# A change to a kernel

A Trainium2 kernel in raw Bass. Each change is traced through the code before it is run; then its result is given, and at the end why.

## The inputs

From the reference program:

~~~python
kernel_name = 'mk_lm_tower_d1_tok_ids768_r4_19dda6'
~~~

The reference program's inputs, by name, type and shape:

~~~text
x: int32 [8, 256]
L0_tok_embed_table: float32 [12565, 64]
L0_tok_proj_up: float32 [192, 64]
L0_attn_Wq: float32 [192, 192]
L0_attn_bq: float32 [192]
L0_attn_Wk: float32 [192, 192]
L0_attn_bk: float32 [192]
L0_attn_Wv: float32 [192, 192]
L0_attn_bv: float32 [192]
L0_ffn_Wg: float32 [192, 4]
L0_ffn_bg: float32 [4]
L0_ffn_We: float32 [4, 192, 4]
L0_ffn_be: float32 [4, 4]
L0_ffn_W1: float32 [4, 4, 192, 768]
L0_ffn_b1: float32 [4, 4, 768]
L0_ffn_W2: float32 [4, 4, 768, 192]
L0_ffn_b2: float32 [4, 4, 192]
L0_ffn_Wp: float32 [192, 192]
L0_ffn_bp: float32 [192]
L0_ffn_gamma: float32 [192]
L0_ffn_beta: float32 [192]
~~~

## The kernel

This version passes the check below. Parts that the changes do not touch are left out, as marked.

~~~python
from contextlib import ExitStack
import numpy as np
import concourse.bass as bass
from concourse import mybir
F32 = mybir.dt.float32
F16 = mybir.dt.float16
BF16 = mybir.dt.bfloat16
I32 = mybir.dt.int32
U32 = mybir.dt.uint32
ALU = mybir.AluOpType
ACT = mybir.ActivationFunctionType
AX = mybir.AxisListType
P = 128
EPS = 1e-5
def at_least(eng, sem, count):
    if isinstance(count, int) and count <= 0:
        return
    eng.wait_ge(sem, count)
def lm_tower(nc, x, table, proj, Wq, bq, Wk, bk, Wv, bv, Wg, bg, We, be, W1, b1, W2, b2, Wp, bp, gamma, beta, out):
    B, S = x.shape
    VOCAB, RANK = table.shape
    D = proj.shape[0]
    G, E = We.shape[0], We.shape[2]
    H = W1.shape[3]
    NT = B * S // P
    TOKENS = NT * P
# ... lines 27 to 32 stand in the diff
    C = 1 + G
    SLOTS = 4
    ROUNDS = -(-(K * TOKENS // P + EX - 1) // SLOTS)
# ... lines 36 to 38 left out
    EARLY = (B - 2) * CB
    FULL = K * TOKENS // P // SLOTS
    assert (CB, RANK, K) == (2, 64, 2) and HC * P == H and S == CB * P
# ... lines 42 to 44 left out
    with ExitStack() as ctx:
        def sb(name, shape, dt=F32):
            return ctx.enter_context(nc.sbuf_tensor(name, shape, dt))
        def sem(name):
            return ctx.enter_context(nc.semaphore(name))
        diff = sb("diff", [P, P])
        ident = sb("ident", [P, P])
        before = sb("before", [P, P], BF16)
# ... lines 53 to 59 left out
        carry = sb("carry", [P, EX, NT])
        row_id = sb("row_id", [P, K, NT])
        dump = sb("dump", [P, ROUNDS, SLOTS])
# ... lines 63 to 73 stand in the diff
        Wp_m = sb("Wp_m", [P, D])
        Wp_r = sb("Wp_r", [DR + EX + 1, D])
        b2_s = sb("b2_s", [EX, D])
        b2T_m = sb("b2T_m", [P, EX])
        b2T_r = sb("b2T_r", [DR, EX])
        b2p = sb("b2p", [EX, D])
# ... lines 80 to 97 stand in the diff
        stats = sb("stats", [P, 2, CB, 6])
        mv = sb("mv", [P, 3, CB, 2])
        ve = sb("ve", [P, 3, CB])
        sd = sb("sd", [P, 3, CB])
        rs = sb("rs", [P, 3, CB])
        tn = sb("tn", [P, 3, CB])
        lg = sb("lg", [P, NT * C, 4])
        runs_known, steps_known, pos_step = (sem(n) for n in ("runs_known", "steps_known", "pos_step"))
        hot_own = sem("hot_own")
        lg_read, experts_counted, experts_mm, tokens_known = (sem(n) for n in (
# ... lines 108 to 121 left out
        both = sb("both", [P, NT, EX], BF16)
# ... lines 123 to 159 left out
        xs_r = [sb(f"xs_r{u}", [DR + 1, P]) for u in range(2)]
        W1_m = [sb(f"W1_m{u}", [P, H]) for u in range(SLOTS)]
        W1_r = [sb(f"W1_r{u}", [DR + 1, H]) for u in range(SLOTS)]
# ... lines 163 to 165 left out
        ys = sb("ys", [P, K, NT, D])
        room = ys[:, 0, :, :].rearrange("p i d -> p (i d)").bitcast(F16)
        hot_lane = room[:, 0:K * NT * P].rearrange("p (m l) -> p m l", l=P)
        hot_tile = room[:, K * NT * P:K * NT * (P + ST)].rearrange("p (m t) -> p m t", t=ST)
        mixT_m = sb("mixT_m", [P, 2, P])
# ... lines 171 to 193 stand in the diff
        ps_tot = pX[1][:, 0:NT * EX].rearrange("p (i e) -> p i e", e=EX)
        ps_inv = pY[0][:, 0:ST]
        ps_expert_row = pY[1][0:1, 0:P]
        ps_experts = pY[1][0:1, 0:STP]
# ... lines 198 to 217 stand in the diff
        lg_ready, lg_exp = sem("lg_ready"), sem("lg_exp")
        picked, counted = sem("picked"), sem("counted")
        hot, hot_t, inv_mm, routed, pool_done, slots_known, ends_known, experts_known, proj_twice = (sem(n) for n in (
            "hot", "hot_t", "inv_mm", "routed", "pool_done", "slots_known", "ends_known", "experts_known", "proj_twice"))
        resid = sem("resid")
        token_copied, dest_copied, pool_passed = sem("token_copied"), sem("dest_copied"), sem("pool_passed")
        tok_in = [sem(f"tok_in{u}") for u in range(SLOTS)]
        w_in = [sem(f"w_in{u}") for u in range(SLOTS)]
        sent = [sem(f"sent{u}") for u in range(SLOTS)]
        xs_mm, xs_ev, up_mm, gelu_done, down_mm, y_ev = (sem(n) for n in (
            "xs_mm", "xs_ev", "up_mm", "gelu_done", "down_mm", "y_ev"))
        moe_done = sem("moe_done")
        ys_in = [sem(f"ys_in{b}") for b in range(B)]
        y1w, mix_done, mixT_mm, mixT_ev, proj_mm, fin_done, fin_out = (sem(n) for n in (
            "y1w", "mix_done", "mixT_mm", "mixT_ev", "proj_mm", "fin_done", "fin_out"))
        var3, sd3, root_step, norm3, z_done, gam_done = (sem(n) for n in (
            "var3", "sd3", "root_step", "norm3", "z_done", "gam_done"))
        W1_e = W1.rearrange("g e d h -> (g e) d h")
        b1_e = b1.rearrange("g e h -> (g e) h")
        W2_e = W2.rearrange("g e (p j) d -> (g e) p (j d)", j=HC)
# ... lines 238 to 246 stand in the diff
        block = ctx.enter_context(nc.Block())
        @block.sync
        def _(sp):
            with nc.allow_non_contiguous_dma(reason="small weights and ids"):
                sp.dma_start(ids[:, :].rearrange("p (b c) -> p b c", c=CB),
# ... lines 252 to 259 stand in the diff
                sp.dma_start(gate_m[:, 1:C, :], we[0:P]).then_inc(gate_in, 16)
                sp.dma_start(gate_r[:, 1:C, :], we[P:D]).then_inc(gate_in, 16)
                sp.dma_start(gate_b[:, 0, :], bg.partition_broadcast(P)).then_inc(gate_in, 16)
                sp.dma_start(gate_b[:, 1:C, :], be.partition_broadcast(P)).then_inc(gate_in, 16)
                sp.dma_start(b2_s[:, :], b2.rearrange("g e d -> (g e) d")).then_inc(b2_in, 16)
                sp.dma_start(Wp_m[:, :], Wp[0:P, :]).then_inc(b2_in, 16)
                sp.dma_start(Wp_r[0:DR, :], Wp[P:D, :]).then_inc(b2_in, 16)
                sp.dma_start(Wp_r[DR + EX:DR + EX + 1, :], bp.rearrange("(a d) -> a d", a=1)).then_inc(tail_in, 16)
                sp.dma_start(gam[:, :], gamma.partition_broadcast(P)).then_inc(tail_in, 16)
                sp.dma_start(bet[:, :], beta.partition_broadcast(P)).then_inc(tail_in, 16)
# ... lines 270 to 276 stand in the diff
                e = sp.value_load(expert[0:1, bass.ds(t, 1)], min_val=0, max_val=EX - 1)
                sp.dma_start(W1_m[u][:, :], W1_e[bass.ds(e, 1), 0:P, :].rearrange("a d h -> (a d) h")).then_inc(w_in[u], 16)
                sp.dma_start(W1_r[u][0:DR, :], W1_e[bass.ds(e, 1), P:D, :].rearrange("a d h -> (a d) h")).then_inc(w_in[u], 16)
                sp.dma_start(W1_r[u][DR:DR + 1, :], b1_e[bass.ds(e, 1), :]).then_inc(w_in[u], 16)
# ... lines 281 to 310 left out
            for b in range(B):
                sp.wait_ge(fin_done, b + 1)
                sp.dma_start(out_b[b], fin[:, CB * b:CB * b + CB, :]).then_inc(fin_out, 16)
            sp.wait_ge(fin_out, 16 * B)
        @block.gpsimd
        def _(pool):
# ... lines 317 to 320 left out
            for i in range(NT):
                pool.indirect_dma_start(emb[:, i, :], None, table, bass.IndirectOffsetOnAxis(
                    ap=ids[:, i:i + 1].bitcast(U32), axis=0)).then_inc(gathered[i // CB], 16)
# ... lines 324 to 330 left out
            pool.wait_ge(tail_in, 48)
            pool.wait_ge(x2_done, B)
            pool.tensor_tensor(h2[:, :, :], h2[:, :, :], bet[:, :].unsqueeze(1).to_broadcast([P, NT, D]),
                               ALU.add).then_inc(resid, 1)
# ... lines 335 to 354 left out
            pool.tensor_scalar(expert_f[:, :], expert_f[:, :], float(EX - 1), None, ALU.min).then_inc(experts_counted, 1)
            pool.wait_ge(steps_known, 1)
            rows = row_id[:, :, :].rearrange("p k i -> p (k i)")
            for m in range(OWN, K * NT):
                pool.tensor_scalar(hot_tile[:, m, :], lane[:, 0:ST], step_of[:, m:m + 1], rows[:, m:m + 1],
                                   ALU.is_equal, ALU.mult).then_inc(hot_t, 1)
            pool.wait_ge(tokens_known, 1)
            pool.wait_ge(x2_out, 16 * B)
# ... lines 363 to 396 left out
            for b in range(B):
                tiles = slice(CB * b, CB * b + CB)
                pool.wait_ge(gam_done, b + 1)
                pool.tensor_tensor(fin[:, tiles, :], fin[:, tiles, :], h2[:, tiles, :], ALU.add).then_inc(fin_done, 1)
        @block.scalar
        def _(act):
            def copy(dst, src, s=None):
                ins = nc.scalar.activation(dst, src, ACT.Copy)
                if s is not None:
                    ins.then_inc(s, 1)
            loads = [0]
            def load_table(function):
                loads[0] += 1
                nc.scalar.activation(idle[:, loads[0]:loads[0] + 1], idle[:, 0:1], function)
# ... lines 411 to 491 stand in the diff
            def body(t, u):
                v = u % 2
                act.wait_ge(up_mm, t + 1)
                at_least(act, down_mm, t - 1)
                nc.scalar.activation(hT[v][:, :], pA[v][:, 0:H], ACT.Gelu).then_inc(gelu_done, 1)
# ... lines 497 to 507 left out
            def scaled(i):
                act.wait_ge(ys_in[i // CB], 16)
                nc.scalar.activation(ys[:, 0, i, :], ys[:, 0, i, :], ACT.Copy, scale=wk[:, 0, i:i + 1]).then_inc(y1w, 1)
# ... lines 511 to 523 left out
            for b in range(B):
                act.wait_ge(var3, b + 1)
                nc.scalar.activation(sd[:, 2, :], ve[:, 2, :], ACT.Sqrt).then_inc(sd3, 1)
# ... lines 527 to 532 left out
                for c in range(CB):
                    nc.scalar.activation(fin[:, CB * b + c, :], ps_y[b % 3][c], ACT.Identity, bias=nm[:, c:c + 1],
                                         scale=rs[:, 2, c:c + 1]).then_inc(z_done, 1)
# ... lines 536 to 538 left out
        def _(dve):
            made = [0]
            def link(ins):
                made[0] += 1
                ins.then_inc(dve_done, 1)
                dve.wait_ge(dve_done, made[0])
            nc.vector.memset(ones[:, :], 1.0)
            nc.vector.memset(carry[:, :, :], 1.0)
            nc.vector.memset(unit[:, :], 1.0)
# ... lines 548 to 554 stand in the diff
            dve.wait_ge(proj_in, 16)
            nc.vector.tensor_copy(proj_s[:, :, 1, :], proj_s[:, :, 0, :]).then_inc(proj_twice, 1)
            nc.vector.tensor_scalar(before[:, :], diff[:, :], 0.0, -1.0, ALU.is_gt, ALU.add).then_inc(masks, 1)
            dve.wait_ge(consts, 2)
            nc.vector.tensor_scalar(step_i[:, 1:2], step_i[:, 0:1], 2, None, ALU.arith_shift_right)
            link(nc.vector.tensor_scalar(step_i[:, 2:3], step_i[:, 0:1], SLOTS - 1, None, ALU.bitwise_and))
            link(nc.vector.tensor_copy(step_f[:, :], step_i[:, 1:3]))
# ... lines 562 to 567 stand in the diff
                link(nc.vector.tensor_tensor(tn[:, n, :], rs[:, n, :], ve[:, n, :], ALU.mult))
                return nc.vector.tensor_tensor(tn[:, n, :], tn[:, n, :], sd[:, n, :], ALU.add)
            def rsqrt(n, ready, root, count):
                root_input(n, ready)
                dve.wait_ge(root, count)
                link(nc.vector.reciprocal(rs[:, n, :], sd[:, n, :]))
                link(newton(n))
                link(nc.vector.reciprocal(rs[:, n, :], tn[:, n, :]))
            V = nc.vector
            def probabilities(lo, hi, n):
                rows = slice(C * lo, C * hi)
                N = C * (hi - lo)
                lg_v = lg[:, rows, :].rearrange("p (i c) e -> p i (c e)", c=C)
                dve.wait_ge(logits, hi // CB)
                V.tensor_tensor(lg_v, ps_lg[:, 4 * C * lo:4 * C * hi].rearrange("p (i n) -> p i n", n=4 * C),
                                gate_b[:, :, :].rearrange("p c e -> p (c e)").unsqueeze(1).to_broadcast([P, hi - lo, 4 * C]),
                                ALU.add).then_inc(lg_read, 1)
                dve.wait_ge(lg_read, n)
                link(V.tensor_reduce(r4[:, rows], lg[:, rows, :], AX.X, ALU.max))
                V.tensor_tensor(lx[:, rows, :], lg[:, rows, :], r4[:, rows].unsqueeze(2).to_broadcast([P, N, 4]),
                                ALU.subtract).then_inc(lg_ready, 1)
# ... lines 589 to 593 left out
            def top(chosen, best, prob, n, keys, kbest):
# ... lines 595 to 598 left out
                return V.tensor_tensor(chosen, keys, kbest.unsqueeze(2).to_broadcast([P, n, 4]), ALU.is_equal)
            def pick(lo, hi):
                rows, tiles, n = slice(C * lo, C * hi), slice(lo, hi), hi - lo
                link(top(first_v[:, rows, :], pmax_v[:, rows], pr_v[:, rows, :], C * n, key[:, rows, :], kmax[:, rows]))
                link(V.scalar_tensor_tensor(out=pg2[:, tiles, :], in0=first[:, tiles, 0, :], scalar=-4.0,
                                            in1=pr[:, tiles, 0, :], op0=ALU.mult, op1=ALU.add))
                link(top(second[:, tiles, :], gmax2[:, tiles], pg2[:, tiles, :], n, key[:, 0:n, :], kmax[:, 0:n]))
                for k, group in enumerate((first[:, tiles, 0, :], second[:, tiles, :])):
                    ins = V.tensor_tensor(sel[:, k, tiles, :].rearrange("p i (g e) -> p i g e", g=G),
                                          group.unsqueeze(3).to_broadcast([P, n, G, E]), first[:, tiles, 1:C, :], ALU.mult)
                link(ins)
# ... lines 610 to 648 stand in the diff
            pick(EARLY, NT).then_inc(picked, 1)
            dve.wait_ge(counted, 1)
            link(V.tensor_copy(total[:, :, :], ps_tot.rearrange("p i e -> p e i")))
            link(V.tensor_tensor_scan(upto[:, :, :].rearrange("p e i -> p (e i)"),
                                      carry[:, :, :].rearrange("p e i -> p (e i)"),
                                      total[:, :, :].rearrange("p e i -> p (e i)"), 0.0, ALU.mult, ALU.add))
            link(V.tensor_scalar(count_i[:, 0, :], upto[:, :, NT - 1], float(P - 1), None, ALU.add))
            link(V.tensor_scalar(count_i[:, 1, :], count_i[:, 0, :], 7, None, ALU.arith_shift_right))
            link(V.tensor_copy(tiles_e[:, :], count_i[:, 1, :]))
            link(V.tensor_tensor_scan(end_e[:, :], unit[:, :], tiles_e[:, :], 0.0, ALU.mult, ALU.add))
            link(V.tensor_tensor(base_e[:, :], end_e[:, :], tiles_e[:, :], ALU.subtract))
            V.tensor_scalar(base_e[:, :], base_e[:, :], float(P), None, ALU.mult).then_inc(ends_known, 1)
# ... lines 661 to 676 left out
            rows = row_id[:, :, :].rearrange("p k i -> p (k i)")
# ... lines 678 to 681 left out
            V.tensor_tensor(beyond[:, :, :], slot_p[:, 0, :].unsqueeze(1).to_broadcast(pairs),
                            run_end[:, :].unsqueeze(2).to_broadcast(pairs), ALU.is_ge).then_inc(pos_step, 1)
            hot_lanes(range(0, 1))
            dve.wait_ge(pos_step, 1)
            V.tensor_tensor(beyond[:, :, :], beyond[:, :, :], run_step[:, :].unsqueeze(2).to_broadcast(pairs),
                            ALU.mult).then_inc(pos_step, 1)
            hot_lanes(range(1, 2))
            dve.wait_ge(pos_step, 2)
            V.tensor_reduce(moved[:, :], beyond[:, :, :].rearrange("p k m -> p m k"), AX.X, ALU.add).then_inc(pos_step, 1)
            hot_lanes(range(2, 3))
            dve.wait_ge(pos_step, 3)
            V.scalar_tensor_tensor(out=step_of[:, :], in0=slot_p[:, 0, :], scalar=float(SLOTS), in1=moved[:, :],
                                   op0=ALU.mult, op1=ALU.add).then_inc(steps_known, 1)
# ... lines 695 to 697 left out
            for q in range(0, OWN, HALF):
                ms = slice(q, q + HALF)
                V.tensor_tensor(hot_tile[:, ms, :], lane[:, 0:ST].unsqueeze(1).to_broadcast([P, HALF, ST]),
                                step_of[:, ms].unsqueeze(2).to_broadcast([P, HALF, ST]), ALU.is_equal).then_inc(hot_own, 1)
                hot_lanes(range(4 + q, 5 + q))
                dve.wait_ge(hot_own, 2 * q // HALF + 1)
                V.tensor_tensor(hot_tile[:, ms, :], hot_tile[:, ms, :],
                                rows[:, ms].unsqueeze(2).to_broadcast([P, HALF, ST]), ALU.mult).then_inc(hot_own, 1)
# ... lines 706 to 727 left out
            def turned(t, v):
                dve.wait_ge(xs_mm, t + 1)
                at_least(dve, up_mm, t - 1)
                V.tensor_copy(xs_m[v][:, :], pX[v][:, 0:P])
                V.tensor_copy(xs_r[v][:, :], pX[v][0:DR + 1, P:2 * P]).then_inc(xs_ev, 1)
            turned(0, 0)
            turned(1, 1)
            def body(t, u, i):
# ... lines 736 to 739 left out
                V.tensor_copy(yo[u][:, :], pY[v][:, 0:D]).then_inc(y_ev, 1)
# ... lines 741 to 751 left out
            def times_gamma(b):
                dve.wait_ge(z_done, CB * b + CB)
                tiles = slice(CB * b, CB * b + CB)
                V.tensor_tensor(fin[:, tiles, :], fin[:, tiles, :], gam[:, :].unsqueeze(1).to_broadcast([P, CB, D]),
                                ALU.mult).then_inc(gam_done, 1)
            def mix(i):
                dve.wait_ge(y1w, i + 1)
                V.scalar_tensor_tensor(out=mixw[:, i, 0:D], in0=ys[:, 1, i, :], scalar=wk[:, 1, i:i + 1],
                                       in1=ys[:, 0, i, :], op0=ALU.mult, op1=ALU.add).then_inc(mix_done, 1)
            for i in range(2 * CB):
                mix(i)
            for b in range(B):
                for c in range(CB):
                    dve.wait_ge(proj_mm, CB * b + c + 1)
                    ins = V.bn_stats(stats[:, 0, c, :], ps_y[b % 3][c])
                link(ins)
                for c in range(CB):
                    ins = V.bn_aggr(mv[:, 2, c, :], stats[:, 0, c, :])
# ... lines 770 to 774 left out
                V.reciprocal(rs[:, 2, :], sd[:, 2, :]).then_inc(root_step, 1)
# ... lines 776 to 782 left out
                V.reciprocal(rs[:, 2, :], tn[:, 2, :]).then_inc(root_step, 1)
                dve.wait_ge(root_step, 3 * b + 3)
                V.scalar_tensor_tensor(out=nm[:, :], in0=mv[:, 2, :, 0], scalar=-1.0, in1=rs[:, 2, :],
                                       op0=ALU.mult, op1=ALU.mult).then_inc(norm3, 1)
            times_gamma(B - 1)
        @block.tensor
        def _(pe):
            def two(out_ap, m_l, m_r, r_l, r_r):
                pe.matmul(out_ap, m_l, r_l, start=True, stop=False)
                return pe.matmul(out_ap, m_r, r_r, start=False, stop=True)
            pe.wait_ge(masks, 2)
            half = ident[0:D // 2, 0:D // 2]
            pe.wait_ge(proj_twice, 1)
# ... lines 796 to 836 stand in the diff
                    mm.then_inc(x2T_mm, 1)
# ... lines 838 to 899 stand in the diff
                pe.wait_ge(hot, m + 1)
                if m < OWN:
                    pe.wait_ge(hot_own, 2 * (m // (OWN // 2)) + 2)
                at_least(pe, hot_t, m + 1 - OWN)
                mm = pe.matmul(ps_inv, hot_lane[:, m, :], hot_tile[:, m, :], start=(m == 0), stop=(m == K * NT - 1))
            mm.then_inc(inv_mm, 1)
            def turn(t, u, loads):
                v = u % 2
                pe.wait_ge(tok_in[u], loads)
                at_least(pe, xs_ev, t - 1)
                pe.transpose(pX[v][:, 0:P], xg[u][:, 0:P], ident[:, :])
                pe.transpose(pX[v][0:DR + 1, P:2 * P], xg[u][:, P:D1], ident[:, :]).then_inc(xs_mm, 1)
            def up(t, u, loads):
# ... lines 913 to 916 left out
                for j in range(HC):
                    mm = two(pA[v][:, j * P:(j + 1) * P], W1_m[u][:, j::HC], W1_r[u][:, j::HC], xs_m[v][:, :], xs_r[v][:, :])
                mm.then_inc(up_mm, 1)
            def down(t, u):
# ... lines 921 to 923 left out
                for j in range(HC):
                    mm = pe.matmul(pY[v][:, 0:D], hT[v][:, j * P:(j + 1) * P], W2_s[u][:, j, :],
                                   start=(j == 0), stop=(j == HC - 1))
                mm.then_inc(down_mm, 1)
# ... lines 928 to 982 left out
~~~

## The check

Each version is built for the chip and then run in the instruction-level simulator with its race detector on. The run must end, and the outputs must be finite and agree with the reference within bounds. A version can fail by a data race, a semaphore race, a deadlock, NaN or inf, wrong values, a read of memory that it has not written, or a refusal by the build. The simulator fills memory that was never written with NaN and refuses most reads of bytes that still belong to an earlier tile.

## Change 1, to the kernel above

~~~diff
--- before.py
+++ after.py
@@ -27,6 +27,7 @@
     CB = S // P
     DR = D - P
     D1 = D + 1
+    R1 = RANK + 1
     EX = G * E
     K = 2
     HC = H // P
@@ -63,11 +64,15 @@
         ids = sb("ids", [P, NT], I32)
         proj_s = sb("proj_s", [D // 2, 2, 2, RANK])
         projT = sb("projT", [P, D])
-        qkv = sb("qkv", [D // 2, 3, 2, D1])
-        AT_m = sb("AT_m", [P, D1])
-        AT_r = sb("AT_r", [DR + 1, D1])
-        WvT_m = sb("WvT_m", [P, D])
-        WvT_r = sb("WvT_r", [DR + 1, D])
+        PcT = sb("PcT", [P, D])
+        Pc = sb("Pc", [D // 2, 2, RANK])
+        pmean = sb("pmean", [P, 8])
+        mean_w = sb("mean_w", [D // 2, D // 2])
+        vkq = sb("vkq", [D // 2, 3, 2, D1])
+        vkqT = sb("vkqT", [D // 2, 3, 2, D])
+        kq = sb("kq", [D // 2, 2, 2, R1])
+        M1T = sb("M1T", [R1, R1])
+        M2 = sb("M2", [R1, D])
         gate_m = sb("gate_m", [P, C, 4])
         gate_r = sb("gate_r", [DR, C, 4])
         gate_b = sb("gate_b", [P, C, 4])
@@ -80,18 +85,13 @@
         gam = sb("gam", [P, D])
         bet = sb("bet", [P, D])
         emb = sb("emb", [P, NT, RANK])
-        lowT = sb("lowT", [P, 2, P])
-        h = sb("h", [P, NT, D])
+        lowT = sb("lowT", [P, B, P])
         h2 = sb("h2", [P, NT, D])
-        xh = sb("xh", [P, 2, CB, D1])
-        xT_m = sb("xT_m", [P, 2, CB * P])
-        xT_r = sb("xT_r", [DR + 1, 2, CB * P])
-        gram_m = sb("gram_m", [P, 2, D1])
-        gram_r = sb("gram_r", [DR + 1, 2, D1])
-        gv_m = sb("gv_m", [P, 2, D])
-        gv_r = sb("gv_r", [DR + 1, 2, D])
-        bb_m = sb("bb_m", [P, 2, D])
-        bb_r = sb("bb_r", [DR + 1, 2, D])
+        lh = sb("lh", [P, 2, CB, R1])
+        lT = sb("lT", [R1, 2, CB * P])
+        gram = sb("gram", [R1, 2, R1])
+        gv = sb("gv", [R1, 2, D])
+        bb = sb("bb", [R1, 2, D])
         x2 = sb("x2", [P, NT, ROW])
         x2T_m = sb("x2T_m", [P, 2, CB * P])
         x2T_r = sb("x2T_r", [DR, 2, CB * P])
@@ -171,23 +171,25 @@
         mixT_r = sb("mixT_r", [DR + EX + 1, 2, P])
         nm = sb("nm", [P, CB])
         idle = sb("idle", [P, 8])
-        fin = h
+        fin = ys[:, 0, :, :]
         pA = [ctx.enter_context(nc.psum_tensor(f"pA{u}", [P, 1024], F32)) for u in range(2)]
         pX = [ctx.enter_context(nc.psum_tensor(f"pX{u}", [P, 512], F32)) for u in range(2)]
         pY = [ctx.enter_context(nc.psum_tensor(f"pY{u}", [P, 512], F32)) for u in range(2)]
         ps_low = pA[0][:, 0:P]
         ps_lg = pA[0][:, P:P + NT * C * 4]
-        ps_h = [pA[0][:, 512:512 + D], pA[1][:, 0:D]]
-        ps_xm = pA[1][:, 512:512 + CB * P]
-        ps_xr = pA[1][0:DR + 1, 512 + CB * P:1024]
-        ps_x2m, ps_x2r = ps_xm, ps_xr[0:DR, :]
-        ps_gm, ps_gr = pX[0][:, 0:D1], pX[0][0:DR + 1, D1:2 * D1]
-        ps_vm, ps_vr = pX[1][:, 0:D], pX[1][0:DR + 1, D:2 * D]
-        ps_bm, ps_br = pY[0][:, 0:D], pY[0][0:DR + 1, D:2 * D]
+        ps_hc = pA[0][:, 512:512 + CB * D].rearrange("p (c d) -> p c d", c=CB)
+        ps_lT = pA[1][0:R1, 0:CB * P]
+        ps_x2m, ps_x2r = pA[1][:, 512:512 + CB * P], pA[1][0:DR, 512 + CB * P:1024]
+        ps_g = pX[0][0:R1, 0:R1]
+        ps_v = pX[1][0:R1, 0:D]
+        ps_b = pY[0][0:R1, 0:D]
         ps_o = pY[1][:, 0:CB * D].rearrange("p (c d) -> p c d", c=CB)
-        ps_am, ps_ar = pX[0][:, 0:D1], pX[0][0:DR + 1, D1:2 * D1]
-        ps_wm, ps_wr = pX[1][:, 0:D], pX[1][0:DR + 1, D:2 * D]
-        ps_pr = pY[0][:, 0:D]
+        ps_pr = pA[1][:, 0:D]
+        ps_mean = pA[1][0:D // 2, 512:512 + RANK]
+        ps_w = [ps[0:D // 2, 0:2 * D].rearrange("p (b n) -> p b n", b=2) for ps in (pX[1], pY[0], pY[1])]
+        ps_m2 = pX[1][0:RANK, 0:D]
+        ps_kq = pY[0][0:D // 2, 0:4 * RANK].rearrange("p (m a r) -> p m a r", m=2, a=2)
+        ps_m1 = pY[1][0:R1, 0:R1]
         ps_2m, ps_2r = pY[0][:, D:D + EX], pY[0][0:DR, D + EX:D + 2 * EX]
         ps_2p = pY[1][0:EX, 0:D]
         ps_rank = pX[0][:, 0:NT * EX].rearrange("p (i e) -> p i e", e=EX)
@@ -198,20 +200,24 @@
         ps_y = [[pY[c][:, 0:D] for c in range(CB)]] + [[pA[u][:, 512 * c:512 * c + D] for c in range(CB)] for u in range(2)]
         ids_in = sem("ids_in")
         gathered = [sem(f"gathered{b}") for b in range(B)]
-        proj_in, qkv_in, gate_in, tail_in, b2_in, b2p_in = (sem(n) for n in (
-            "proj_in", "qkv_in", "gate_in", "tail_in", "b2_in", "b2p_in"))
+        proj_in, vkq_in, gate_in, tail_in, b2_in, b2p_in = (sem(n) for n in (
+            "proj_in", "vkq_in", "gate_in", "tail_in", "b2_in", "b2p_in"))
         consts, idle_set = sem("consts"), sem("idle_set")
         dve_done = sem("dve_done")
         masks = sem("masks")
-        setup_mm, setup_ev = sem("setup_mm"), sem("setup_ev")
+        projT_mm, projT_ev, mean_mm, PcT_done, Pc_done = (sem(n) for n in (
+            "projT_mm", "projT_ev", "mean_mm", "PcT_done", "Pc_done"))
+        vkqT_mm, vkqT_ev, M2_mm, M2_ev, kq_mm, kq_ev, M1_mm, M1_ev, kq_bias = (sem(n) for n in (
+            "vkqT_mm", "vkqT_ev", "M2_mm", "M2_ev", "kq_mm", "kq_ev", "M1_mm", "M1_ev", "kq_bias"))
+        b2T_mm, b2T_ev, b2p_mm, b2p_ev = (sem(n) for n in ("b2T_mm", "b2T_ev", "b2p_mm", "b2p_ev"))
         low_mm, low_ev = sem("low_mm"), sem("low_ev")
-        h_mm, h_ev, h_norm = sem("h_mm"), sem("h_ev"), sem("h_norm")
-        var1, sd1, var2, sd2 = (sem(n) for n in ("var1", "sd1", "var2", "sd2"))
-        xT_mm, xT_ev = sem("xT_mm"), sem("xT_ev")
+        h_mm, h_read, l_done = sem("h_mm"), sem("h_read"), sem("l_done")
+        var12, sd12 = sem("var12"), sem("sd12")
+        lT_mm, lT_ev = sem("lT_mm"), sem("lT_ev")
         gram_mm, gram_ev = sem("gram_mm"), sem("gram_ev")
         gv_mm, gv_ev = sem("gv_mm"), sem("gv_ev")
         bb_mm, bb_ev = sem("bb_mm"), sem("bb_ev")
-        att_mm, h2_done, x2_done = sem("att_mm"), sem("h2_done"), sem("x2_done")
+        att_mm, h2_ev, x2_done = sem("att_mm"), sem("h2_ev"), sem("x2_done")
         x2_out = sem("x2_out")
         x2T_mm, x2T_ev = sem("x2T_mm"), sem("x2T_ev")
         logits = sem("logits")
@@ -238,9 +244,11 @@
         x_store = x_rows.rearrange("(p i) d -> p i d", i=NT)
         y_load = y_rows[0:K * TOKENS, :].rearrange("(k p i) d -> k p i d", k=K, i=NT)
         out_b = out.rearrange("b (p c) d -> b p c d", c=CB)
-        STEPS = B + 2
+        STEPS = B + 3
         def stage(s, off):
             return 0 <= s - off < B
+        def norms(s):
+            return slice(0 if stage(s, 0) else 1, 2 if stage(s, 2) else 1)
         def tiles_in_use(eng):
             eng.wait_ge(experts_known, 1)
             return eng.value_load(tiles_used[0:1, 0:1], min_val=FULL * SLOTS, max_val=ST)
@@ -252,8 +260,10 @@
                              x.rearrange("b (p c) -> p b c", c=CB)).then_inc(ids_in, 16)
                 sp.dma_start(proj_s[:, :, 0, :], proj.rearrange("(p a) r -> p a r", a=2)).then_inc(proj_in, 16)
                 for n, (w, b) in enumerate(((Wv, bv), (Wk, bk), (Wq, bq))):
-                    sp.dma_start(qkv[:, n, :, 0:D], w.rearrange("(p a) d -> p a d", a=2)).then_inc(qkv_in, 16)
-                    sp.dma_start(qkv[:, n, :, D:D1], b.rearrange("(p a o) -> p a o", a=2, o=1)).then_inc(qkv_in, 16)
+                    sp.dma_start(vkq[:, n, :, 0:D], w.rearrange("(p a) d -> p a d", a=2)).then_inc(vkq_in, 16)
+                for n, b in enumerate((bk, bq)):
+                    sp.dma_start(vkq[:, 1 + n, :, D:D1], b.rearrange("(p a o) -> p a o", a=2, o=1)).then_inc(vkq_in, 16)
+                sp.dma_start(M2[RANK:R1, :], bv.rearrange("(a d) -> a d", a=1)).then_inc(vkq_in, 16)
                 we = We.rearrange("g d e -> d g e")
                 sp.dma_start(gate_m[:, 0, :], Wg[0:P, :]).then_inc(gate_in, 16)
                 sp.dma_start(gate_r[:, 0, :], Wg[P:D, :]).then_inc(gate_in, 16)
@@ -270,7 +280,7 @@
             for b in range(B):
                 sp.wait_ge(x2_done, b + 1)
                 sp.dma_start(x_store[:, CB * b:CB * b + CB, :], x2[:, CB * b:CB * b + CB, :]).then_inc(x2_out, 16)
-            sp.wait_ge(setup_ev, 4)
+            sp.wait_ge(b2p_ev, 1)
             sp.dma_start(Wp_r[DR:DR + EX, :], b2p[:, :]).then_inc(b2p_in, 16)
             sp.wait_ge(experts_known, 1)
             def load(t, u):
@@ -411,81 +421,73 @@
             def exponentials(lo, hi):
                 act.wait_ge(lg_ready, 1 if lo == 0 else 2)
                 nc.scalar.activation(lg[:, C * lo:C * hi, :], lx[:, C * lo:C * hi, :], ACT.Exp).then_inc(lg_exp, 1)
-            def halves(rows):
-                return rows.rearrange("q (p a) -> q a p", a=2)
-            def turned(rows):
-                return rows.rearrange("q (a p) -> q a p", a=2)
-            act.wait_ge(setup_mm, 1)
-            copy(halves(projT[:, :]), turned(ps_pr), setup_ev)
+            act.wait_ge(projT_mm, 1)
+            copy(projT[:, :].rearrange("q (p a) -> q a p", a=2), ps_pr.rearrange("q (a p) -> q a p", a=2), projT_ev)
             act.wait_ge(idle_set, 1)
             load_table(ACT.Sqrt)
-            def attention_weights():
-                act.wait_ge(setup_mm, 2)
-                copy(halves(WvT_m[:, :]), turned(ps_wm))
-                copy(halves(WvT_r[:, :]), turned(ps_wr))
-                nc.scalar.activation(AT_m[:, :], ps_am, ACT.Copy, scale=float(D) ** -0.5)
-                nc.scalar.activation(AT_r[:, :], ps_ar, ACT.Copy, scale=float(D) ** -0.5).then_inc(setup_ev, 1)
+            def low_turned(b):
+                act.wait_ge(low_mm, b + 1)
+                copy(lowT[:, b, :], ps_low, low_ev)
+            low_turned(0)
             for s in range(STEPS):
-                if stage(s, 0):
-                    b = s
-                    act.wait_ge(low_mm, b + 1)
-                    at_least(act, h_mm, b - 1)
-                    copy(lowT[:, b % 2, :], ps_low, low_ev)
+                if s == 0:
+                    for m in range(3):
+                        act.wait_ge(vkqT_mm, m + 1)
+                        copy(vkqT[:, m, :, :], ps_w[m], vkqT_ev)
+                if stage(s, 2):
+                    b = s - 2
+                    act.wait_ge(att_mm, b + 1)
+                    copy(h2[:, CB * b:CB * b + CB, :], ps_o, h2_ev)
+                if stage(s, 3):
+                    b = s - 3
+                    act.wait_ge(x2T_mm, b + 1)
+                    at_least(act, logits, b - 1)
+                    copy(x2T_m[:, b % 2, :], ps_x2m)
+                    copy(x2T_r[:, b % 2, :], ps_x2r, x2T_ev)
+                if stage(s, 1):
+                    b = s - 1
+                    act.wait_ge(gram_mm, b + 1)
+                    at_least(act, gv_mm, b - 1)
+                    copy(gram[:, b % 2, :], ps_g, gram_ev)
+                    act.wait_ge(lT_mm, b + 1)
+                    at_least(act, att_mm, b - 1)
+                    copy(lT[:, b % 2, :], ps_lT, lT_ev)
+                if s == 1:
+                    act.wait_ge(M2_mm, 1)
+                    copy(M2[0:RANK, :].rearrange("q (p a) -> q a p", a=2), ps_m2.rearrange("q (a p) -> q a p", a=2), M2_ev)
+                    act.wait_ge(kq_mm, 1)
+                    copy(kq[:, :, :, 0:RANK], ps_kq, kq_ev)
+                if s == B + 1:
+                    exponentials(0, EARLY)
+                    load_table(ACT.Sqrt)
+                if stage(s, 0) or stage(s, 2):
+                    act.wait_ge(var12, s + 1)
+                    ns = norms(s)
+                    nc.scalar.activation(sd[:, ns, :], ve[:, ns, :], ACT.Sqrt).then_inc(sd12, 1)
+                if s == B or s == B + 1:
+                    load_table(ACT.Exp)
                 if stage(s, 1):
                     b = s - 1
                     act.wait_ge(gv_mm, b + 1)
                     at_least(act, bb_mm, b - 1)
-                    copy(gv_m[:, b % 2, :], ps_vm)
-                    copy(gv_r[:, b % 2, :], ps_vr, gv_ev)
-                if s >= B:
-                    load_table(ACT.Exp)
-                if stage(s, 0):
-                    b = s
-                    act.wait_ge(h_mm, b + 1)
-                    for c in range(CB):
-                        copy(h[:, CB * b + c, :], ps_h[c], h_ev)
-                if stage(s, 2):
-                    b = s - 2
-                    act.wait_ge(x2T_mm, b + 1)
-                    at_least(act, logits, b - 1)
-                    copy(x2T_m[:, b % 2, :], ps_x2m)
-                    copy(x2T_r[:, b % 2, :], ps_x2r, x2T_ev)
-                if s == B:
-                    exponentials(0, EARLY)
-                if stage(s, 0):
-                    act.wait_ge(var1, s + 1)
-                    nc.scalar.activation(sd[:, 0, :], ve[:, 0, :], ACT.Sqrt).then_inc(sd1, 1)
-                if s == 0:
-                    attention_weights()
+                    copy(gv[:, b % 2, :], ps_v, gv_ev)
+                if stage(s, -1):
+                    low_turned(s + 1)
+                if s == 1:
+                    act.wait_ge(M1_mm, 1)
+                    nc.scalar.activation(M1T[:, :], ps_m1, ACT.Copy, scale=float(D) ** -0.5).then_inc(M1_ev, 1)
                 if stage(s, 1):
                     b = s - 1
                     act.wait_ge(bb_mm, b + 1)
                     at_least(act, att_mm, b - 1)
-                    copy(bb_m[:, b % 2, :], ps_bm)
-                    copy(bb_r[:, b % 2, :], ps_br, bb_ev)
-                if stage(s, 0):
-                    b = s
-                    act.wait_ge(gram_mm, b + 1)
-                    at_least(act, gv_mm, b - 1)
-                    copy(gram_m[:, b % 2, :], ps_gm)
-                    copy(gram_r[:, b % 2, :], ps_gr, gram_ev)
-                    act.wait_ge(xT_mm, b + 1)
-                    at_least(act, att_mm, b - 1)
-                    copy(xT_m[:, b % 2, :], ps_xm)
-                    copy(xT_r[:, b % 2, :], ps_xr, xT_ev)
-                if s == B:
-                    load_table(ACT.Sqrt)
-                if stage(s, 1):
-                    b = s - 1
-                    act.wait_ge(var2, b + 1)
-                    nc.scalar.activation(sd[:, 1, :], ve[:, 1, :], ACT.Sqrt).then_inc(sd2, 1)
-            act.wait_ge(setup_mm, 3)
+                    copy(bb[:, b % 2, :], ps_b, bb_ev)
+            act.wait_ge(b2T_mm, 1)
             copy(b2T_m[:, :], ps_2m)
-            copy(b2T_r[:, :], ps_2r, setup_ev)
+            copy(b2T_r[:, :], ps_2r, b2T_ev)
             exponentials(EARLY, NT)
             load_table(ACT.Gelu)
-            act.wait_ge(setup_mm, 4)
-            copy(b2p[:, :], ps_2p, setup_ev)
+            act.wait_ge(b2p_mm, 1)
+            copy(b2p[:, :], ps_2p, b2p_ev)
             act.wait_ge(experts_mm, 1)
             copy(expert[:, :], ps_experts)
             copy(tiles_used[:, :], end_e[0:1, EX - 1:EX], experts_known)
@@ -548,7 +550,8 @@
             nc.vector.memset(idle[:, :], 1.0).then_inc(idle_set, 1)
             nc.vector.memset(x2[:, :, D:ROW], 1.0)
             nc.vector.memset(mixw[:, :, D + EX:D + EX + 1], 1.0)
-            link(nc.vector.memset(xh[:, :, :, D:D1], 1.0))
+            nc.vector.memset(mean_w[:, :], 1.0 / D)
+            link(nc.vector.memset(lh[:, :, :, RANK:R1], 1.0))
             nc.vector.memset(carry[:, :, 0:1], 0.0)
             dve.wait_ge(consts, 1)
             nc.vector.tensor_scalar(ident[:, :], diff[:, :], 0.0, None, ALU.is_equal).then_inc(masks, 1)
@@ -562,6 +565,15 @@
             for k in range(1, SLOTS):
                 ins = nc.vector.tensor_scalar(later[:, k - 1:k], step_f[:, 1:2], float(k), None, ALU.is_ge)
             ins.then_inc(masks, 1)
+            dve.wait_ge(projT_ev, 1)
+            link(nc.vector.bn_stats(pmean[:, 0:6], projT[:, :]))
+            link(nc.vector.bn_aggr(pmean[:, 6:8], pmean[:, 0:6]))
+            nc.vector.tensor_scalar(PcT[:, :], projT[:, :], pmean[:, 6:7], None, ALU.subtract).then_inc(PcT_done, 1)
+            dve.wait_ge(mean_mm, 1)
+            nc.vector.tensor_tensor(Pc[:, :, :], proj_s[:, :, 0, :], ps_mean.unsqueeze(1).to_broadcast([D // 2, 2, RANK]),
+                                    ALU.subtract).then_inc(Pc_done, 1)
+            dve.wait_ge(vkq_in, 96)
+            nc.vector.tensor_copy(kq[:, :, :, RANK:R1], vkq[:, 1:3, :, D:D1]).then_inc(kq_bias, 1)
             def root_input(n, ready):
                 nc.vector.tensor_scalar(ve[:, n, :], mv[:, n, :, 1], EPS, 0.25, ALU.add, ALU.mult).then_inc(ready, 1)
             def newton(n):
@@ -610,39 +622,39 @@
                 return V.tensor_tensor(both[:, tiles, :], sel[:, 0, tiles, :], sel[:, 1, tiles, :], ALU.add)
             for s in range(STEPS):
                 if stage(s, 0):
-                    b = s
+                    dve.wait_ge(h_mm, s + 1)
                     for c in range(CB):
-                        dve.wait_ge(h_ev, CB * b + c + 1)
-                        ins = nc.vector.bn_stats(stats[:, 0, c, :], h[:, CB * b + c, :])
-                    link(ins)
-                    nc.vector.bn_aggr(mv[:, 0, 0, :], stats[:, 0, 0, :])
-                    link(nc.vector.bn_aggr(mv[:, 0, 1, :], stats[:, 0, 1, :]))
-                    rsqrt(0, var1, sd1, b + 1)
-                    at_least(dve, xT_mm, b - 1)
-                    for c in range(CB):
-                        ins = nc.vector.tensor_scalar(xh[:, b % 2, c, 0:D], h[:, CB * b + c, :], mv[:, 0, c, 0:1],
-                                                      rs[:, 0, c:c + 1], ALU.subtract, ALU.mult)
-                    ins.then_inc(h_norm, 1)
-                if s == B:
+                        ins = V.bn_stats(stats[:, 0, c, :], ps_hc[:, c, :])
+                    ins.then_inc(h_read, 1)
+                    dve.wait_ge(h_read, s + 1)
+                if s == B + 1:
                     dve.wait_ge(gate_in, 96)
                     dve.wait_ge(consts, 9)
                     probabilities(0, EARLY, 1)
-                if stage(s, 1):
-                    b = s - 1
-                    tiles = slice(CB * b, CB * b + CB)
-                    dve.wait_ge(att_mm, b + 1)
-                    nc.vector.tensor_tensor(h2[:, tiles, :], ps_o, h[:, tiles, :], ALU.add).then_inc(h2_done, 1)
-                    dve.wait_ge(h2_done, b + 1)
+                if stage(s, 2):
+                    b = s - 2
+                    dve.wait_ge(h2_ev, b + 1)
                     for c in range(CB):
-                        ins = nc.vector.bn_stats(stats[:, 1, c, :], h2[:, CB * b + c, :])
+                        ins = V.bn_stats(stats[:, 1, c, :], h2[:, CB * b + c, :])
                     link(ins)
+                if stage(s, 0) or stage(s, 2):
+                    ns = norms(s)
+                    for n in range(ns.start, ns.stop):
+                        for c in range(CB):
+                            ins = V.bn_aggr(mv[:, n, c, :], stats[:, n, c, :])
+                    link(ins)
+                    rsqrt(ns, var12, sd12, s + 1)
+                if stage(s, 0):
+                    b = s
+                    at_least(dve, lT_mm, b - 1)
                     for c in range(CB):
-                        ins = nc.vector.bn_aggr(mv[:, 1, c, :], stats[:, 1, c, :])
-                    link(ins)
-                    rsqrt(1, var2, sd2, b + 1)
+                        ins = V.tensor_scalar(lh[:, b % 2, c, 0:RANK], emb[:, CB * b + c, :], rs[:, 0, c:c + 1], None, ALU.mult)
+                    ins.then_inc(l_done, 1)
+                if stage(s, 2):
+                    b = s - 2
                     for c in range(CB):
-                        ins = nc.vector.tensor_scalar(x2[:, CB * b + c, 0:D], h2[:, CB * b + c, :], mv[:, 1, c, 0:1],
-                                                      rs[:, 1, c:c + 1], ALU.subtract, ALU.mult)
+                        ins = V.tensor_scalar(x2[:, CB * b + c, 0:D], h2[:, CB * b + c, :], mv[:, 1, c, 0:1],
+                                              rs[:, 1, c:c + 1], ALU.subtract, ALU.mult)
                     ins.then_inc(x2_done, 1)
             pick(0, EARLY)
             probabilities(EARLY, NT, 2)
@@ -796,41 +808,70 @@
             for a in range(2):
                 mm = pe.transpose(ps_pr[:, a * D // 2:(a + 1) * D // 2],
                                   proj_s[:, a, :, :].rearrange("p c r -> p (c r)"), half)
-            mm.then_inc(setup_mm, 1)
-            pe.wait_ge(setup_ev, 1)
-            def attention_weights():
-                pe.wait_ge(qkv_in, 16 * 6)
-                for a in range(2):
-                    pe.transpose(ps_wm[:, a * D // 2:(a + 1) * D // 2], qkv[:, 0, a, 0:P], half)
-                    pe.transpose(ps_wr[:, a * D // 2:(a + 1) * D // 2], qkv[:, 0, a, P:D1], half)
-                two(ps_am, qkv[:, 1, 0, 0:P], qkv[:, 1, 1, 0:P], qkv[:, 2, 0, :], qkv[:, 2, 1, :])
-                two(ps_ar, qkv[:, 1, 0, P:D1], qkv[:, 1, 1, P:D1], qkv[:, 2, 0, :], qkv[:, 2, 1, :]).then_inc(setup_mm, 1)
+            mm.then_inc(projT_mm, 1)
+            for a in range(2):
+                mm = pe.matmul(ps_mean, mean_w[:, :], proj_s[:, a, 0, :], start=(a == 0), stop=(a == 1))
+            mm.then_inc(mean_mm, 1)
+            def turn_weights():
+                pe.wait_ge(vkq_in, 96)
+                pe.wait_ge(PcT_done, 1)
+                for m in range(3):
+                    for c in range(2):
+                        for a in range(2):
+                            mm = pe.transpose(ps_w[m][:, c, a * D // 2:(a + 1) * D // 2], vkq[:, m, a, c:D:2], half)
+                    mm.then_inc(vkqT_mm, 1)
+            def halves(out_ap, lhsT, rhs):
+                for c in range(2):
+                    mm = pe.matmul(out_ap, lhsT(c), rhs(c), start=(c == 0), stop=(c == 1))
+                return mm
+            def products_of_weights():
+                pe.wait_ge(Pc_done, 1)
+                pe.wait_ge(vkqT_ev, 3)
+                halves(ps_m2, lambda c: Pc[:, c, :], lambda c: vkqT[:, 0, c, :]).then_inc(M2_mm, 1)
+                for m in range(2):
+                    for a in range(2):
+                        mm = halves(ps_kq[:, m, a, :], lambda c: vkqT[:, 1 + m, c, a * D // 2:(a + 1) * D // 2],
+                                    lambda c: Pc[:, c, :])
+                mm.then_inc(kq_mm, 1)
+            def low_turn(b):
+                pe.wait_ge(gathered[b], 16 * CB)
+                at_least(pe, low_ev, b)
+                pe.transpose(ps_low, emb[:, CB * b:CB * b + CB, :].rearrange("p c r -> p (c r)"),
+                             ident[:, :]).then_inc(low_mm, 1)
+            def token_logits(b, c):
+                i = CB * b + c
+                return two(ps_lg[:, i * 4 * C:(i + 1) * 4 * C], x2T_m[:, b % 2, c * P:(c + 1) * P],
+                           x2T_r[:, b % 2, c * P:(c + 1) * P],
+                           gate_m[:, :, :].rearrange("p c e -> p (c e)"), gate_r[:, :, :].rearrange("p c e -> p (c e)"))
+            low_turn(0)
             for s in range(STEPS):
                 if stage(s, 0):
                     b = s
-                    pe.wait_ge(gathered[b], 16 * CB)
-                    at_least(pe, low_ev, b)
-                    pe.transpose(ps_low, emb[:, CB * b:CB * b + CB, :].rearrange("p c r -> p (c r)"),
-                                 ident[:, :]).then_inc(low_mm, 1)
-                if stage(s, 1):
-                    b = s - 1
-                    q = b % 2
-                    pe.wait_ge(gram_ev, b + 1)
-                    at_least(pe, gv_ev, b)
-                    two(ps_vm, gram_m[:, q, 0:P], gram_r[:, q, 0:P], WvT_m[:, :], WvT_r[:, :])
-                    two(ps_vr, gram_m[:, q, P:D1], gram_r[:, q, P:D1], WvT_m[:, :], WvT_r[:, :]).then_inc(gv_mm, 1)
-                if stage(s, 0):
-                    b = s
                     pe.wait_ge(low_ev, b + 1)
-                    at_least(pe, h_ev, CB * b)
+                    if b == 0:
+                        pe.wait_ge(PcT_done, 1)
+                    at_least(pe, h_read, b)
                     for c in range(CB):
-                        mm = pe.matmul(ps_h[c], lowT[c * RANK:(c + 1) * RANK, b % 2, :],
-                                       projT[c * RANK:(c + 1) * RANK, :], start=True, stop=True)
+                        mm = pe.matmul(ps_hc[:, c, :], lowT[c * RANK:(c + 1) * RANK, b, :],
+                                       PcT[c * RANK:(c + 1) * RANK, :], start=True, stop=True)
                     mm.then_inc(h_mm, 1)
+                if s == 0:
+                    turn_weights()
                 if stage(s, 2):
                     b = s - 2
+                    q = b % 2
+                    pe.wait_ge(bb_ev, b + 1)
+                    pe.wait_ge(lT_ev, b + 1)
+                    at_least(pe, h2_ev, b)
+                    for c in range(CB):
+                        pe.matmul(ps_o[:, c, :], lT[:, q, c * P:(c + 1) * P], bb[:, q, :], start=True, stop=False)
+                        mm = pe.matmul(ps_o[:, c, :], lowT[c * RANK:(c + 1) * RANK, b, :],
+                                       projT[c * RANK:(c + 1) * RANK, :], start=False, stop=True)
+                    mm.then_inc(att_mm, 1)
+                if stage(s, 3):
+                    b = s - 3
                     pe.wait_ge(x2_done, b + 1)
-                    pe.wait_ge(xT_ev, min(b + 2, B))
+                    at_least(pe, x2T_ev, b)
                     for c in range(CB):
                         pe.transpose(ps_x2m[:, c * P:(c + 1) * P], x2[:, CB * b + c, 0:P], ident[:, :])
                         mm = pe.transpose(ps_x2r[:, c * P:(c + 1) * P], x2[:, CB * b + c, P:D], ident[:, :])
@@ -838,62 +879,59 @@
                 if stage(s, 1):
                     b = s - 1
                     q = b % 2
-                    pe.wait_ge(gv_ev, b + 1)
-                    at_least(pe, bb_ev, b)
-                    two(ps_bm, AT_m[:, 0:P], AT_r[:, 0:P], gv_m[:, q, :], gv_r[:, q, :])
-                    two(ps_br, AT_m[:, P:D1], AT_r[:, P:D1], gv_m[:, q, :], gv_r[:, q, :]).then_inc(bb_mm, 1)
-                if stage(s, 2):
-                    b = s - 2
+                    pe.wait_ge(l_done, b + 1)
+                    at_least(pe, gram_ev, b)
+                    for c in range(CB):
+                        mm = pe.matmul(ps_g, lh[:, q, c, :], lh[:, q, c, :], start=(c == 0), stop=(c == CB - 1))
+                    mm.then_inc(gram_mm, 1)
+                    at_least(pe, lT_ev, b)
+                    for c in range(CB):
+                        mm = pe.transpose(ps_lT[:, c * P:(c + 1) * P], lh[:, q, c, :], ident[:, :])
+                    mm.then_inc(lT_mm, 1)
+                if s == 1:
+                    products_of_weights()
+                if stage(s, 3):
+                    b = s - 3
                     if b == 0:
                         pe.wait_ge(gate_in, 96)
                     pe.wait_ge(x2T_ev, b + 1)
+                    pe.wait_ge(low_ev, min(s + 1, B))
                     if b == EARLY // CB:
                         pe.wait_ge(lg_read, 1)
-                    for c in range(CB):
-                        i = CB * b + c
-                        mm = two(ps_lg[:, i * 4 * C:(i + 1) * 4 * C], x2T_m[:, b % 2, c * P:(c + 1) * P],
-                                 x2T_r[:, b % 2, c * P:(c + 1) * P],
-                                 gate_m[:, :, :].rearrange("p c e -> p (c e)"), gate_r[:, :, :].rearrange("p c e -> p (c e)"))
-                    mm.then_inc(logits, 1)
+                    token_logits(b, 0)
                 if stage(s, 1):
                     b = s - 1
-                    q = b % 2
-                    pe.wait_ge(bb_ev, b + 1)
-                    pe.wait_ge(xT_ev, b + 1)
-                    at_least(pe, h2_done, b)
-                    for c in range(CB):
-                        mm = two(ps_o[:, c, :], xT_m[:, q, c * P:(c + 1) * P], xT_r[:, q, c * P:(c + 1) * P],
-                                 bb_m[:, q, :], bb_r[:, q, :])
-                    mm.then_inc(att_mm, 1)
-                if stage(s, 0):
-                    b = s
-                    if s == 0:
-                        attention_weights()
-                        pe.wait_ge(setup_ev, 2)
-                    q = b % 2
-                    pe.wait_ge(h_norm, b + 1)
-                    at_least(pe, gram_ev, b)
-                    for rows, lo, hi in ((ps_gm, 0, P), (ps_gr, P, D1)):
-                        for c in range(CB):
-                            mm = pe.matmul(rows, xh[:, q, c, lo:hi], xh[:, q, c, :], start=(c == 0), stop=(c == CB - 1))
-                    mm.then_inc(gram_mm, 1)
-                    at_least(pe, x2T_ev, b - 1)
-                    for c in range(CB):
-                        pe.transpose(ps_xm[:, c * P:(c + 1) * P], xh[:, q, c, 0:P], ident[:, :])
-                        mm = pe.transpose(ps_xr[:, c * P:(c + 1) * P], xh[:, q, c, P:D1], ident[:, :])
-                    mm.then_inc(xT_mm, 1)
+                    if b == 0:
+                        pe.wait_ge(M2_ev, 1)
+                    pe.wait_ge(gram_ev, b + 1)
+                    at_least(pe, gv_ev, b)
+                    pe.matmul(ps_v, gram[:, b % 2, :], M2[:, :], start=True, stop=True).then_inc(gv_mm, 1)
+                if stage(s, 3):
+                    token_logits(s - 3, 1).then_inc(logits, 1)
+                if stage(s, -1):
+                    low_turn(s + 1)
+                if s == 1:
+                    pe.wait_ge(kq_ev, 1)
+                    pe.wait_ge(kq_bias, 1)
+                    halves(ps_m1, lambda a: kq[:, 0, a, :], lambda a: kq[:, 1, a, :]).then_inc(M1_mm, 1)
+                    pe.wait_ge(M1_ev, 1)
+                if stage(s, 1):
+                    b = s - 1
+                    pe.wait_ge(gv_ev, b + 1)
+                    at_least(pe, bb_ev, b)
+                    pe.matmul(ps_b, M1T[:, :], gv[:, b % 2, :], start=True, stop=True).then_inc(bb_mm, 1)
             pe.wait_ge(b2_in, 48)
             pe.wait_ge(bb_ev, B)
             pe.transpose(ps_2m, b2_s[:, 0:P], ident[0:EX, 0:EX])
-            pe.transpose(ps_2r, b2_s[:, P:D], ident[0:EX, 0:EX]).then_inc(setup_mm, 1)
-            pe.wait_ge(setup_ev, 3)
-            pe.wait_ge(h2_done, B)
-            two(ps_2p, b2T_m[:, :], b2T_r[:, :], Wp_m[:, :], Wp_r[0:DR, :]).then_inc(setup_mm, 1)
+            pe.transpose(ps_2r, b2_s[:, P:D], ident[0:EX, 0:EX]).then_inc(b2T_mm, 1)
+            pe.wait_ge(b2T_ev, 1)
+            pe.wait_ge(h2_ev, B)
+            two(ps_2p, b2T_m[:, :], b2T_r[:, :], Wp_m[:, :], Wp_r[0:DR, :]).then_inc(b2p_mm, 1)
             pe.wait_ge(picked, 1)
             chosen = both[:, :, :].rearrange("p i e -> p (i e)")
             pe.matmul(ps_rank.rearrange("p i e -> p (i e)"), before[:, :], chosen, start=True, stop=True)
             pe.matmul(ps_tot.rearrange("p i e -> p (i e)"), ones[:, :], chosen, start=True, stop=True).then_inc(counted, 1)
-            pe.wait_ge(setup_ev, 4)
+            pe.wait_ge(b2p_ev, 1)
             pe.wait_ge(experts_counted, 1)
             pe.transpose(ps_expert_row, expert_f[:, :], ident[:, :]).then_inc(experts_mm, 1)
             for m in range(K * NT):
~~~

### Trace

1. The diff, hunk by hunk.
- Hunk 1 adds `R1 = RANK + 1` = 65.
- Hunk 2 replaces `qkv`, `AT_*`, `WvT_*` by `PcT`, `Pc`, `pmean`, `mean_w`, `vkq`, `vkqT`, `kq`, `M1T`, `M2`.
- Hunk 3 drops `h`, `xh`, `xT_*` and the split `gram/gv/bb`; `lowT` gets B slots; adds `lh`, `lT`, `gram`, `gv`, `bb`.
- Hunk 4 sets `fin = ys[:, 0, :, :]` and remaps PSUM: `ps_hc` in pA[0] bank 1, `ps_lT` and `ps_pr` in pA[1] bank 0, `ps_x2*` and `ps_mean` in pA[1] bank 1, `ps_g` in pX[0], `ps_v`, `ps_w[0]`, `ps_m2` in pX[1], `ps_b`, `ps_w[1]`, `ps_kq` in pY[0], `ps_o`, `ps_w[2]`, `ps_m1` in pY[1].
- Hunk 5 gives each setup stage its own semaphore.
- Hunk 6 sets `STEPS = B + 3` and adds `norms(s)`.
- Hunk 7 loads `vkq`, and `bv` into `M2[RANK:R1]`, on `vkq_in`.
- Hunk 8 waits on `b2p_ev`.
- Hunk 9 rewrites the ScalarE loop.
- Hunks 10 to 12 add VectorE memsets, centring of `proj`, and a merged norm loop.
- Hunks 13 and 14 rewrite the TensorE setup and loop.

2. The matmuls into `ps_hc`. The new lines are `pe.matmul(ps_hc[:, c, :], lowT[c * RANK:(c + 1) * RANK, b, :], PcT[c * RANK:(c + 1) * RANK, :], start=True, stop=True)` for c = 0, 1. With RANK = 64, c = 0 takes operands from partitions 0 to 63 and c = 1 from 64 to 127. The Trainium skill page "TensorE: Matmul & The Clock Gate" states that the row tile position follows the start partition of the operands, so these are row tiles 0 and 64, and that matmuls in distinct row groups run concurrently.

3. Where do the two write? `ps_hc = pA[0][:, 512:512 + CB * D]` starts at column 512, the first column of bank 1 of pA[0]. c = 0 writes columns 512 to 512+D and c = 1 writes 512+D to 512+2D. pA[0] has 1024 columns, so 2D ≤ 512 and both stay in bank 1. Both write all 128 output partitions, hence all four quadrants. The removed code had `ps_h = [pA[0][:, 512:512 + D], pA[1][:, 0:D]]`, one bank for each row tile.

4. Does anything order c = 1 behind c = 0? The waits `low_ev`, `PcT_done` and `h_read` all stand before the `for c` loop, and `then_inc(h_mm, 1)` is on the last matmul only. No wait lies between the two. The Trainium skill page "PSUM — Partial Sum Buffer" states that different row tiles may not access one bank at the same time, that software must synchronise them, and that two such writes of one tiling mode into one bank and quadrant raise the collision error. Program order of start and end does not keep them from overlapping. This is an unordered pair of PSUM writes into one bank, met at s = 0 on every schedule.

5. What runs before that point, and could it fail earlier? `vkq_in`: three weights, two biases and the `M2` row make 6 × 16 = 96, which agrees with both `wait_ge(vkq_in, 96)`. The transposes into `ps_pr` and the `ps_mean` matmuls use different banks of pA[1] and both start at partition 0. ScalarE reads `ps_pr` (bank 0) while TensorE writes `ps_mean` (bank 1); no shared bank. `mean_w` is written by a memset that precedes `link(...memset(lh...))`, and TensorE's `wait_ge(masks, 2)` follows later VectorE increments, so the operand is written first. `low_turn(0)` writes `ps_low` in pA[0] bank 0 after `gathered[0]`, and `low_turned(0)` reads after `low_mm`.

6. The centring on VectorE. `bn_stats` on `projT` waits `projT_ev`; `link` separates stats, aggregate and the `tensor_scalar` that reads `pmean[:, 6:7]`. `Pc` has one PSUM input, `ps_mean`, behind `mean_mm`. `kq[..., RANK:R1]` reads `vkq[:, 1:3, :, D:D1]`, which the two bias DMAs write. `vkq[:, 0, :, D]` is never written, and the transposes read `c:D:2` only, so it is never read.

7. Bank reuse at s = 0 and 1. `ps_w[0..2]` are written after `PcT_done` and read after `vkqT_mm`; `products_of_weights` waits `vkqT_ev` ≥ 3 before writing `ps_m2` and `ps_kq`. `ps_lT` at s = 1 shares a bank with `ps_pr`; `PcT_done` follows `projT_ev`, which closes that. `ps_v` waits `M2_ev`; `ps_m1` waits `kq_ev`, later than `vkqT_ev` 3; `ps_b` follows the `kq_ev` wait; `ps_o` at s = 2 follows `pe.wait_ge(M1_ev, 1)`. `ps_x2m` at s = 3 follows `Pc_done`, the last reader of `ps_mean`.

8. Semaphore counts of the norms. `var12` and `sd12` rise once for each s from 0 to B+1, since `stage(s, 0) or stage(s, 2)` holds throughout for B ≥ 2; waits of s + 1 agree. `norms(0)` is slice(0, 1), `norms(2)` is slice(0, 2) for B > 2, `norms(B+1)` is slice(1, 2). Only written rows of `stats` are read.

9. Is there a cycle at s = 1? TensorE: `l_done` 1, gram, `lT`, products, `M2_ev`, `gram_ev`, `gv_mm`, `low_turn(2)`, `kq_ev`, `M1_mm`, `M1_ev`, `bb_mm`. ScalarE: gram, `lT`, `M2`, `kq`, Sqrt on `var12` 2, `gv`, `low_turned(2)`, `M1T`, `bb`. `var12` 2 needs `h_mm` 2, issued at the top of the TensorE step. Each wait is met by an earlier instruction. At the last steps, `exponentials(0, EARLY)` at s = B+1 needs `logits` ≥ B−2, given at TensorE step B; `lg_read` 1 is awaited at b = B−2, s = B+1, after VectorE's `probabilities` in the same step. No cycle appears.

10. pA[0] bank 0 in the steady state. `token_logits` writes `ps_lg` after `low_ev` ≥ min(s+1, B), which covers the last `ps_low` read issued so far, and the next `low_turn` comes after both tokens. `ps_low` is next read after `low_mm`, whose transpose completes behind the logits matmuls.

11. The residual into `ps_o`. Each c issues a full-row matmul on `lT` (65 rows) with `start=True`, then a 64-row matmul at partition 0 or 64 into the same pY[1] bank. Row 64 of the 65-row operand lies in the strip from 64, so each neighbouring pair overlaps in row groups; whether that pairing collides, the Trainium skill does not say. It comes at s = 2, later than step 4. The written-bits are sound, because group c = 0 is closed before c = 1 starts.

12. `fin` over `ys[:, 0]`. ScalarE writes `fin[:, CB*b + c]` from `ps_y`, which depends through `proj_mm` on `mix` having read that tile. The deciding waits are in lines left out. This lies at the end of the run.

13. Weighing. Counts, first writes and setup bank reuse close. The certain fault is step 4: two row tiles, partitions 0 and 64, write bank 1 of pA[0] back to back with no semaphore between them, first at s = 0, before steps 11 and 12 are reached. The forecast is a PSUM bank conflict reported as a data race; a pass would need the detector to accept queue order across row tiles, and the removed separate banks point against that.

Verdict before the run: it fails with a data race (chance of passing: 14 in 100).

### Result

The version failed with a data race.

~~~text
PsumBankConflict: PSUM bank conflict (core 0): PE WRITE(pA0) and the earlier PE WRITE(pA0) both use PSUM bank 1, partitions 0-31, and nothing orders them: the earlier instruction is PE instruction #6 and engine PE is only synchronized with PE instructions through #5. PSUM collision: two Tensor Engine matmuls from different row tiles (stationary operands at SBUF partitions 0 and 64, tiling mode 64x128) write the same PSUM bank quadrant (partitions 0-127 and 0-127) without ordering. The PE array runs different row tiles of one tiling mode concurrently; on trn2 this is NRT error 1004 (PSUM_COLLISION) at 4 or more fp32 columns per matmul and silently wrong sums at 1-2 columns.
Prior Instruction I-2784 :  PE Matmult wait:S[PcT_done]>=1 out=[dt.float32@pA0_set+512:[[1024, 128], [1, 192]]] in=[dt.float32@PcT_set:[[192, 64], [1, 192]], dt.float32@lowT_set:[[1024, 64], [1, 128]]] start_tensor_calc=True stop_tensor_calc=True tile_size=(64, 128) tile_position=(0, 0) 
Current Instruction I-2785 :  PE Matmult out=[dt.float32@pA0_set+704:[[1024, 128], [1, 192]]] in=[dt.float32@PcT_set+12288:[[192, 64], [1, 192]], dt.float32@lowT_set+65536:[[1024, 64], [1, 128]]] start_tensor_calc=True stop_tensor_calc=True tile_size=(64, 128) tile_position=(64, 0)  update:S[h_mm]++1
~~~

## Trying a fix

Step 4 found this fault: PE #6, I-2784, writes `pA0` from column 512 with row tile 0; I-2785 writes from 704 with row tile 64, same bank 1, without a wait. An order between them is needed. The residual matmuls into `ps_o`, step 11, repeat those row tiles.

~~~diff
--- before.py
+++ after.py
@@ -212,4 +212,5 @@
         b2T_mm, b2T_ev, b2p_mm, b2p_ev = (sem(n) for n in ("b2T_mm", "b2T_ev", "b2p_mm", "b2p_ev"))
         low_mm, low_ev = sem("low_mm"), sem("low_ev")
+        row_turn = sem("row_turn")
         h_mm, h_read, l_done = sem("h_mm"), sem("h_read"), sem("l_done")
         var12, sd12 = sem("var12"), sem("sd12")
@@ -844,4 +845,9 @@
                            x2T_r[:, b % 2, c * P:(c + 1) * P],
                            gate_m[:, :, :].rearrange("p c e -> p (c e)"), gate_r[:, :, :].rearrange("p c e -> p (c e)"))
+            turns = [0]
+            def in_turn(ins):
+                turns[0] += 1
+                ins.then_inc(row_turn, 1)
+                pe.wait_ge(row_turn, turns[0])
             low_turn(0)
             for s in range(STEPS):
@@ -855,4 +861,6 @@
                         mm = pe.matmul(ps_hc[:, c, :], lowT[c * RANK:(c + 1) * RANK, b, :],
                                        PcT[c * RANK:(c + 1) * RANK, :], start=True, stop=True)
+                        if c < CB - 1:
+                            in_turn(mm)
                     mm.then_inc(h_mm, 1)
                 if s == 0:
@@ -865,5 +873,5 @@
                     at_least(pe, h2_ev, b)
                     for c in range(CB):
-                        pe.matmul(ps_o[:, c, :], lT[:, q, c * P:(c + 1) * P], bb[:, q, :], start=True, stop=False)
+                        in_turn(pe.matmul(ps_o[:, c, :], lT[:, q, c * P:(c + 1) * P], bb[:, q, :], start=True, stop=False))
                         mm = pe.matmul(ps_o[:, c, :], lowT[c * RANK:(c + 1) * RANK, b, :],
                                        projT[c * RANK:(c + 1) * RANK, :], start=False, stop=True)
~~~

The wait on `row_turn` puts the completion of row tile 0 before row tile 64 in `ps_hc`. In `ps_o` each residual matmul waits for the matmul on `lT` before it, which for c = 1 also stands behind the residual of c = 0. Only TensorE raises and awaits the new semaphore, so `h_mm` and `att_mm` keep their counts and no cycle arises. The risks are one more semaphore and a later fault, perhaps around `fin` over `ys`, that the first hid. Chance of passing: 78 in 100.

The patched version passed the check.

The pass confirms that waiting on `row_turn` clears the reported conflict; the patched version was not run on a chip. It cures the fault and keeps the change's shared banks, but gives up the overlap of the two row tiles. The waits in the `ps_o` loop were not tested alone, and the one at c = 0 is more order than the row-tile rule needs, since both its matmuls start at partition 0.

## Why change 1 failed

The rule comes from the message and from the Trainium skill page "PSUM — Partial Sum Buffer", which agree: different row tiles of one tiling mode run concurrently and must not write one bank and quadrant unsynchronised. Disjoint columns do not help. The original kernel protected the same two row tiles by `ps_h = [pA[0][:, 512:512 + D], pA[1][:, 0:D]]`. By that page a chip would raise error 1004 here (not run).

The trace in hindsight. Step 4 decided it and holds, with the row tiles of step 2 and the bank of step 3. The message settles the doubt of step 13 about queue order across row tiles.

Step 11 weighed neighbouring matmuls and missed the two 64-row matmuls, at partitions 0 and 64, which both write pY[1] with one 65-row matmul between them. The patched version puts waits between these, so its pass does not tell whether the check would have refused them, and settles nothing about a chip without the waits. Step 12 rested on left-out lines; the patched version keeps `fin` over `ys[:, 0]` and passes.

To carry over. When a change packs PSUM outputs into one bank, check the operand start partition of every matmul that writes that bank. Matmuls on different row tiles of one tiling mode (here 64-row operands at partitions 0 and 64) that would write one bank and quadrant need separate banks, or a semaphore wait or an explicit drain between them, even at disjoint columns.
